# A change to a kernel

A Trainium2 kernel in raw Bass. Each change is traced through the code before it is run; then its result is given, and at the end why.

## The inputs

From the reference program:

~~~python
kernel_name = 'mk_recurrent_d1_jaxref_r8_f1a464'
_drawn_inputs = setup_inputs
def setup_inputs(seed: int=0):
    np.random.seed(seed)
    _w = jnp.asarray
    def _L0_attn_setup():
        import jax, jax.numpy as jnp
        import numpy as np
        HIDDEN = 256
        HEADS = 16
        HEAD_DIM = HIDDEN // HEADS
        NEG = -10000000000.0
        key = jax.random.key(seed)
        k1, k2, k3 = jax.random.split(key, 3)
        x = jax.random.normal(k1, (2, 256, HIDDEN), dtype=jnp.float32)
        w_qkv = jax.random.normal(k2, (HIDDEN, 3 * HIDDEN), dtype=jnp.float32) / np.sqrt(HIDDEN)
        w_out = jax.random.normal(k3, (HIDDEN, HIDDEN), dtype=jnp.float32) / np.sqrt(HIDDEN)
        return {'x': x, 'w_qkv': w_qkv, 'w_out': w_out}
    _L0_attn_in = _L0_attn_setup()
    def _L0_ffn_setup():
        import jax, jax.numpy as jnp
        import numpy as np
        N_BLOCKS = 6
        DIM = 256
        HIDDEN = 4 * DIM
        LN_EPS = 1e-05
        W_SCALE = 0.02
        def _block(x, w1, b1, w2, b2):
            h = jax.nn.gelu(jnp.einsum('bsd,hd->bsh', x, w1) + b1, approximate=False)
            return jnp.einsum('bsh,dh->bsd', h, w2) + b2 + x
        def _layernorm(x, g, b):
            mu = jnp.mean(x, axis=-1, keepdims=True)
            var = jnp.mean(jnp.square(x - mu), axis=-1, keepdims=True)
            return (x - mu) * jax.lax.rsqrt(var + LN_EPS) * g + b
        key = jax.random.key(seed)
        ks = jax.random.split(key, 4)
        x = jax.random.normal(ks[0], (4, 256, DIM), dtype=jnp.float32)
        W1 = jax.random.normal(ks[1], (N_BLOCKS, HIDDEN, DIM), dtype=jnp.float32) * W_SCALE
        B1 = jnp.zeros((N_BLOCKS, HIDDEN), dtype=jnp.float32)
        W2 = jax.random.normal(ks[2], (N_BLOCKS, DIM, HIDDEN), dtype=jnp.float32) * W_SCALE
        B2 = jnp.zeros((N_BLOCKS, DIM), dtype=jnp.float32)
        LN_G = jnp.ones((N_BLOCKS - 1, DIM), dtype=jnp.float32)
        LN_B = jnp.zeros((N_BLOCKS - 1, DIM), dtype=jnp.float32)
        return {'x': x, 'W1': W1, 'B1': B1, 'W2': W2, 'B2': B2, 'LN_G': LN_G, 'LN_B': LN_B}
    _L0_ffn_in = _L0_ffn_setup()
    _d = {'L0_attn_x': _L0_attn_in['x'], 'L0_attn_w_qkv': _L0_attn_in['w_qkv'], 'L0_attn_w_out': _L0_attn_in['w_out'], 'L0_ffn_W1': _L0_ffn_in['W1'], 'L0_ffn_B1': _L0_ffn_in['B1'], 'L0_ffn_W2': _L0_ffn_in['W2'], 'L0_ffn_B2': _L0_ffn_in['B2'], 'L0_ffn_LN_G': _L0_ffn_in['LN_G'], 'L0_ffn_LN_B': _L0_ffn_in['LN_B']}
    _x0 = _d['L0_attn_x']
    _d['L0_attn_x'] = jax.random.normal(jax.random.fold_in(jax.random.key(seed), 1), (4, 1024, 256), dtype=_x0.dtype)
    del _x0
    return _d
def setup_inputs(seed=0):
    import zlib
    import numpy as np
    out = dict(_drawn_inputs(seed))
    spreads = {'L0_ffn_B1': (0.0, 0.8),
     'L0_ffn_B2': (0.0, 0.363),
     'L0_ffn_LN_G': (1.0, 0.568),
     'L0_ffn_LN_B': (0.0, 0.443)}
    factors = {}
    for name, (base, spread) in spreads.items():
        noise = np.random.default_rng([zlib.crc32(name.encode()), seed]).standard_normal(out[name].shape)
        drawn = base * np.exp(spread * noise) if base else spread * noise
        out[name] = jnp.asarray(drawn.astype(out[name].dtype))
    for name, factor in factors.items():
        out[name] = (out[name] * factor).astype(out[name].dtype)
    return out
~~~

## The kernel

This version passes the check below. Parts that the changes do not touch are left out, as marked.

~~~python
from contextlib import ExitStack
import concourse.bass as bass
from concourse import mybir
F32 = mybir.dt.float32
F32R = mybir.dt.float32r
BF16 = mybir.dt.bfloat16
ALU = mybir.AluOpType
ACT = mybir.ActivationFunctionType
AX_X = mybir.AxisListType.X
P = 128
BATCH, SEQ, DIM = 4, 1024, 256
TOK = BATCH * SEQ
HEADS, HD = 16, 16
HALVES = DIM // P
GT = 512
TILES = GT // P
GROUPS = TOK // GT
# ... lines 18 to 20 left out
CH = HID // P
EPS = 1e-5
HG = 4
QT = SEQ // P
BANK = 512
PARTS = 2
STACK = 3 * HD
ROWS = STACK + PARTS
SIDE = P // 2
SPARE = SIDE - STACK
PAIR = 2
N_GROUPS = BATCH * HG
# ... lines 33 to 39 stand in the diff
NEG = -1.0e30
class Bufs:
    def __init__(self, nc, ctx):
        self.nc, self.ctx = nc, ctx
    def sb(self, name, shape, dt=F32):
        return self.ctx.enter_context(self.nc.sbuf_tensor(name, shape, dt))
    def ps(self, name, shape, dt=F32):
        return self.ctx.enter_context(self.nc.psum_tensor(name, shape, dt))
    def sem(self, name):
        return self.ctx.enter_context(self.nc.semaphore(name))
def max_pieces():
    def own(qt, c, col=0):
        return qt, qt // HG, c, P * (qt % HG + 1), col
    def far(qt, c):
        return qt, 0, c, BANK, 0
    both = range(PAIR)
    pieces = [[own(2, c), own(0, c, BANK - P)] for c in both] + [[own(1, c, BANK // 2 * c) for c in both]]
    pieces += [[own(3, c)] for c in both] + [[far(4, c)] for c in both]
    pieces += [[own(6, c), own(4, c, BANK - P)] for c in both] + [[far(5, c)] for c in both]
    pieces += [[own(5, c, BANK // 2 * c) for c in both]] + [[far(6, c)] for c in both]
    return pieces + [[far(7, c)] for c in both] + [[own(7, c)] for c in both]
PIECES = max_pieces()
# ... lines 62 to 64 left out
def lay_out_stacks(sp, scratch, ones, n, laid):
    bt, hg = divmod(n, HG)
    for to, src, order in ((scratch["sq"], scratch["q"], (0, 0, 1)), (scratch["sk"], scratch["k"], (0, 1, 0))):
        for side in range(2):
            first = HG * HD * hg + PAIR * HD * side
            for r, part in enumerate(order):
                rows = src[first:first + PAIR * HD, part, SEQ * bt:SEQ * (bt + 1)].rearrange("(c d) n -> d c n", d=HD)
                sp.dma_start(to[n, SIDE * side + r * HD:SIDE * side + (r + 1) * HD, :, :], rows).then_inc(laid, 16)
    for name, first, rows in (("sk", STACK, SPARE), ("sq", STACK, SPARE), ("sk", SIDE + STACK, PARTS)):
        to = scratch[name][n, first:first + rows, :, :].rearrange("a c (t q) -> a (c t) q", q=P)
        sp.dma_start(to, ones[0:rows].broadcast_to([rows, PAIR * QT, P])).then_inc(laid, 16)
LAYING = 2 * 2 * 3 + 3
def load_stacks(sp, scratch, to_q, to_k, n, loaded):
    for to, src in ((to_q, scratch["sq"]), (to_k, scratch["sk"])):
        for side in range(2):
            rows = slice(SIDE * side, SIDE * side + ROWS)
            sp.dma_start(to[rows, :, :].bitcast(F32), src[n, rows, :, :]).then_inc(loaded, 16)
def reload_k(sp, scratch, to_k, n, loaded):
    rows = slice(0, SIDE + STACK)
    sp.dma_start(to_k[rows, :, :].bitcast(F32), scratch["sk"][n, rows, :, :]).then_inc(loaded, 16)
def reload_q(sp, scratch, to_q, n, loaded):
    for rows in (slice(0, SIDE + STACK), slice(SIDE + STACK, SIDE + ROWS)):
        sp.dma_start(to_q[rows, :, :].bitcast(F32), scratch["sq"][n, rows, :, :]).then_inc(loaded, 16)
# ... lines 88 to 91 left out
def augment(nc, pool, keep, n):
    bt, hg = divmod(n, HG)
    pool.wait_ge(keep["v_loaded"][bt % 2], 16 * (bt // 2 + 1))
    values = keep["vb"][(AHEAD + bt) % 2][:, :, HG * HD * hg:HG * HD * (hg + 1)].rearrange("p t (h d) -> p t h d", d=HD)
    nc.gpsimd.tensor_copy(keep["va"][n % 2][:, :, :, 0:HD], values).then_inc(keep["v_ready"], 1)
class MaxSearch:
    def __init__(s, nc, b, scratch, keep, mx):
# ... lines 99 to 101 left out
        s.unused = b.sb("x_unused", [P, 2, 2, BANK], BF16)
        s.mx = [*mx, b.sb("x_mx1", [P, 2, HG, QT])]
        s.nm = b.sb("x_nm", [P, PARTS, HG * QT])
        s.nmt = b.sb("x_nmt", [PARTS * HG * QT, P])
        s.loaded = [b.sem(f"x_loaded{u}") for u in range(2)]
        s.done, s.maxed = b.sem("x_done"), b.sem("x_maxed")
        s.chain, s.nm_ready, s.stored = b.sem("x_chain"), b.sem("x_nm_ready"), b.sem("x_stored")
        s.visits = []
        for m in range(N_GROUPS):
# ... lines 111 to 114 left out
        s.visits.append((N_GROUPS - 1, NP))
        s.at = {visit: i for i, visit in enumerate(s.visits)}
    def load(s, sp, m):
        if m >= 2:
            sp.wait_ge(s.done, s.at[m - 2, NP - 1] + 1)
        rows = slice(0, SIDE + STACK)
        sp.dma_start(s.q[m % 2][rows, :, :].bitcast(F32), s.scratch["sq"][m, rows, :, :]).then_inc(s.loaded[m % 2], 16)
        sp.dma_start(s.k[m % 2][rows, :, :].bitcast(F32), s.scratch["sk"][m, rows, :, :]).then_inc(s.loaded[m % 2], 16)
    def store(s, sp, m):
        sp.wait_ge(s.maxed, 2 * s.at[m, NP] + 2)
        for part in range(PARTS):
            for side in range(2):
                first = part * HG * QT + side * PAIR * QT
                row = SIDE * side + STACK + part
                to = s.scratch["sq"][m, row:row + 1, :, :].rearrange("a c (t q) -> a (c t) q", q=P)
                sp.dma_start(to, s.nmt[first:first + PAIR * QT, :]).then_inc(s.stored, 16)
    def pe_visit(s, pe, s_ps, v, bufs):
        m, p = s.visits[v]
        before = 2 * (v - bufs + 1)
        if p == NP:
            pe.wait_ge(s.nm_ready, m + 1)
            pe.wait_ge(s.maxed, before)
            s.nc.tensor.transpose(s_ps[0:PARTS * HG * QT, 0, 0:P], s.nm[:].rearrange("p a m -> p (a m)"), s.ident[:]).then_inc(s.done, 1)
# ... lines 138 to 140 left out
        for part, (qt, half, c, keys, col) in enumerate(PIECES[p]):
            for side in range(2):
                if part == 0 and before > 0:
                    pe.wait_ge(s.maxed, before - 1 + side)
                rows = slice(SIDE * side, SIDE * side + STACK)
                i = s.nc.tensor.matmul(s_ps[:, side, col:col + keys], s.q[m % 2][rows, c, qt * P:(qt + 1) * P],
                                       s.k[m % 2][rows, c, half * BANK:half * BANK + keys], start=True, stop=True)
        i.then_inc(s.done, 1)
    def dve_visit(s, dve, s_ps, v):
        m, p = s.visits[v]
        dve.wait_ge(s.done, v + 1)
        if p == NP:
            if m:
                dve.wait_ge(s.stored, STORES * m)
            s.nc.vector.tensor_copy(s.nmt[:], s_ps[0:PARTS * HG * QT, 0, 0:P]).then_inc(s.maxed, 2)
            return
        mx = s.mx[m % 2]
        qt, half, c, keys, _ = PIECES[p][0]
        if qt // HG != half:
            s.nc.vector.reduce_max(mx[:, half, c::PAIR, qt], s_ps[:, :, 0:keys], AX_X).then_inc(s.maxed, 2)
        else:
            for side in range(2):
                for qt, half, c, keys, col in PIECES[p]:
                    h = PAIR * side + c
                    i = s.nc.vector.tensor_tensor_reduce(s.unused[:, v % 2, side, col:col + keys], s_ps[:, side, col:col + keys],
                                                         s.causal[:, BANK - keys:BANK], 1.0, NEG, ALU.add, ALU.max, mx[:, half, h:h + 1, qt])
# ... lines 167 to 169 left out
    def dve_negate(s, dve, m, step):
        mx, nc = s.mx[m % 2], s.nc
        flat = mx[:, 0, :, :].rearrange("p h t -> p (h t)")
        if step == 0:
            dve.wait_ge(s.maxed, 2 * s.at[m, NP - 1] + 2)
            nc.vector.tensor_tensor(mx[:, 0, :, QT // 2:QT], mx[:, 0, :, QT // 2:QT], mx[:, 1, :, QT // 2:QT], ALU.max).then_inc(s.chain, 1)
        elif step == 1:
            dve.wait_ge(s.chain, 2 * m + 1)
            nc.vector.tensor_scalar(s.nm[:, 0, :].bitcast(F32R), flat, -1.0, None, ALU.mult).then_inc(s.chain, 1)
        else:
            dve.wait_ge(s.chain, 2 * m + 2)
            nc.vector.scalar_tensor_tensor(s.nm[:, 1, :].bitcast(F32R), flat, -1.0, s.nm[:, 0, :], ALU.mult, ALU.subtract).then_inc(s.nm_ready, 1)
# ... lines 182 to 185 left out
def load_bias(sp, keep, b1, b2, i):
    loaded = keep["bias_loaded"][i % 2]
    sp.dma_start(keep["b1s"][i % 2][:], b1[i]).then_inc(loaded, 16)
    sp.dma_start(keep["b2s"][i % 2][:, 0, :], b2[i:i + 1, :].broadcast_to([P, DIM])).then_inc(loaded, 16)
# ... lines 190 to 192 left out
def low_piece(nc, keep, par, g):
    cols = slice(P * g, P * (g + 1))
    w1h, w1l, w2h, w2l = (keep[n][par] for n in ("w1h", "w1l", "w2h", "w2l"))
    nc.vector.tensor_tensor(w1l[:, :, cols], keep["raw1"][g % 2], w1h[:, :, cols].bitcast(F32), ALU.subtract)
    return nc.vector.tensor_tensor(w2l[:, g, :], keep["raw2"][g % 2], w2h[:, g, :].bitcast(F32), ALU.subtract)
def split_piece(nc, dve, keep, par, g, high, high_count):
    cols = slice(P * g, P * (g + 1))
    w1h, w1l, w2h, w2l = (keep[n][par] for n in ("w1h", "w1l", "w2h", "w2l"))
    raw1, raw2 = keep["raw1"][g % 2], keep["raw2"][g % 2]
    nc.vector.tensor_copy(w1h[:, :, cols], raw1)
    nc.vector.tensor_copy(w2h[:, g, :], raw2).then_inc(high, 1)
    dve.wait_ge(high, high_count)
    nc.vector.tensor_tensor(w1l[:, :, cols], raw1, w1h[:, :, cols].bitcast(F32), ALU.subtract)
# ... lines 206 to 209 left out
def store_part(sp, scratch, keep, g, m):
    rows = scratch["q" if m < 2 else "k"][P * (m % 2):P * (m % 2) + P]
    sp.dma_start(rows[:, :, GT * g:GT * (g + 1)], part_tile(keep, g % 2, m).bitcast(F32)).then_inc(keep["part_stored"][g % 2][m], 16)
def project(nc, x, wqkv, w1t, w2t, b1, b2, scratch, keep):
    xres, ident = keep["xres"], keep["ident"]
    with ExitStack() as ctx:
# ... lines 216 to 219 left out
        part = [[part_tile(keep, u, m) for m in range(4)] for u in range(2)]
# ... lines 221 to 229 left out
        w_loaded = [b.sem(f"p_w_loaded{part}") for part in range(3)]
        x_loaded = [b.sem(f"p_x_loaded{g}") for g in range(GROUPS)]
        x0_loaded = [b.sem(f"p_x0_loaded{part}") for part in range(2)]
# ... lines 233 to 244 left out
        FIRST = [slice(0, TILES // 2), slice(TILES // 2, TILES)]
        WCOLS = [slice(DIM * part, DIM * (part + 1)) for part in range(3)]
        block = ctx.enter_context(nc.Block())
        @block.sync
        def _(sp):
            xg = x.rearrange("(g j p) d -> g p j d", p=P, j=TILES)
            def load_x(g):
                sp.dma_start(xres[:, TILES * g:TILES * (g + 1), :], xg[g]).then_inc(x_loaded[g], 16)
            for part, tiles in enumerate(FIRST):
                sp.dma_start(xres[:, tiles, :], xg[0][:, tiles, :]).then_inc(x0_loaded[part], 16)
            for part, cols in enumerate(WCOLS):
                sp.dma_start(w_raw[:, :, cols], wqkv.rearrange("(c p) n -> p c n", p=P)[:, :, cols]).then_inc(w_loaded[part], 16)
# ... lines 257 to 262 left out
            def store_values(g):
                first = TILES * (g % 2)
                sp.dma_start(scratch["v"][g // 2, :, first:first + TILES, :], vout[g % 2][:]).then_inc(v_stored[g % 2], 16)
# ... lines 266 to 279 left out
        def _(pool):
# ... lines 281 to 288 left out
            diagonal = keep["causal"][:, BANK - P:BANK]
            nc.gpsimd.affine_select(out=diagonal, in_=diagonal, compare_op=ALU.is_ge, fill=NEG,
                                    base=0, pattern=[[-1, P]], channel_multiplier=1).then_inc(half_ready, 1)
            for u in range(2):
                nc.gpsimd.memset(keep["va"][u][:, :, :, HD:2 * HD], 1.0)
            for part, tiles in enumerate(FIRST):
                pool.wait_ge(var0_ready, part + 1)
# ... lines 296 to 300 left out
        def _(dve):
            def statistics(g):
                u = g % 2
                dve.wait_ge(x_loaded[g], 16)
# ... lines 305 to 312 left out
                nc.vector.tensor_scalar(var[u][:], mv[u][:, :, 1], EPS, None, ALU.add).then_inc(var_ready, 1)
            def norm(g):
                u = g % 2
                dve.wait_ge(rstd_ready, g)
                for j in range(TILES):
                    i = nc.vector.tensor_scalar(xres[:, TILES * g + j, :], xres[:, TILES * g + j, :], mv[u][:, j, 0:1],
                                                rstd[u][:, j:j + 1], ALU.subtract, ALU.mult)
# ... lines 320 to 325 left out
            def split_low(g, m):
                to = part[g % 2][m]
                dve.wait_ge(part0_done, 4 * g + m + 1)
                nc.vector.scalar_tensor_tensor(to[:, 1, :], qk_ps[m][:], 0.25 if m < 2 else 1.0,
                                               to[:, 0, :].bitcast(F32), ALU.mult, ALU.subtract).then_inc(part1_done, 1)
# ... lines 331 to 333 left out
            def statistics0(part):
                dve.wait_ge(x0_loaded[part], 16)
                for j in range(TILES)[FIRST[part]]:
                    i = nc.vector.bn_stats(stats[0][:, j, :], xres[:, j, :])
                i.then_inc(stats0_done, 1)
                dve.wait_ge(stats0_done, part + 1)
                for j in range(TILES)[FIRST[part]]:
                    i = nc.vector.bn_aggr(mv[0][:, j, :], stats[0][:, j, :])
                i.then_inc(mean0_done, 1)
                dve.wait_ge(mean0_done, part + 1)
                nc.vector.tensor_scalar(var[0][:, FIRST[part]], mv[0][:, FIRST[part], 1], EPS, None, ALU.add).then_inc(var0_ready, 1)
            def norm0(part):
                dve.wait_ge(rstd0_ready, part + 1)
                for j in range(TILES)[FIRST[part]]:
                    i = nc.vector.tensor_scalar(xres[:, j, :], xres[:, j, :], mv[0][:, j, 0:1], rstd[0][:, j:j + 1], ALU.subtract, ALU.mult)
                i.then_inc(normed0, 1)
            def split_w(part):
                cols = WCOLS[part]
                dve.wait_ge(w_high, part + 1)
                nc.vector.tensor_tensor(wl[:, :, cols], w_raw[:, :, cols], wh[:, :, cols].bitcast(F32), ALU.subtract).then_inc(w_split, 1)
# ... lines 354 to 378 left out
        def _(act):
# ... lines 380 to 384 left out
            def part0(g, m):
# ... lines 386 to 388 left out
                nc.scalar.activation(part[g % 2][m][:, 0, :], qk_ps[m][:], ACT.Copy,
# ... lines 390 to 395 left out
            def high_w(part):
                cols = WCOLS[part]
                act.wait_ge(w_loaded[part], 16)
                nc.scalar.activation(wh[:, :, cols], w_raw[:, :, cols], ACT.Copy).then_inc(w_high, 1)
# ... lines 400 to 416 left out
        def _(pe):
            pe.wait_ge(ident_ready, 2)
            def transpose0():
                for part, tiles in enumerate(FIRST):
                    pe.wait_ge(normed0, part + 1)
# ... lines 422 to 425 left out
            def transpose(g):
                pe.wait_ge(normed, g)
                pe.wait_ge(low_done, g)
                for c in range(HALVES):
                    for j in range(TILES):
                        i = nc.tensor.transpose(tr_ps[:, c, j * P:(j + 1) * P], xres[:, TILES * g + j, c * P:(c + 1) * P], ident[:])
                i.then_inc(transposed, 1)
            def queries_keys(g):
                u = g % 2
                for m in range(4):
# ... lines 436 to 439 left out
                    elif m == 2:
                        pe.wait_ge(w_split, 2)
                    cols = slice(P * m, P * m + P)
                    for c in range(HALVES):
                        for w, t in ((wh, gth), (wh, gtl), (wl, gth)):
                            i = nc.tensor.matmul(qk_ps[m][:], w[:, c, cols], t[u][:, c, :],
# ... lines 446 to 448 left out
            def values(g):
# ... lines 450 to 454 left out
                for j in range(TILES):
                    for c in range(HALVES):
                        for t, w in ((gth, wh), (gth, wl), (gtl, wh)):
                            first = c == 0 and t is gth and w is wh
                            i = nc.tensor.matmul(v_ps[:, j, :], t[u][:, c, j * P:(j + 1) * P],
                                                 w[:, c, 2 * DIM:3 * DIM], start=(first and j % 2 == 0),
                                                 stop=(c == HALVES - 1 and t is gtl), skip_group_check=True)
# ... lines 462 to 480 left out
def mlp(nc, w1t, w2t, b1, b2, ln_g, ln_b, scratch, keep, search):
# ... lines 482 to 488 left out
    def rows(t):
        first = TILES * ((t + GROUPS - 1) % GROUPS)
        return xres[:, first:first + TILES, :]
    with ExitStack() as ctx:
# ... lines 493 to 505 left out
        blocks, columns = keep["blocks"], keep["columns"]
        h_ps = [b.ps(f"m_h_ps{k}", [P, GT]) for k in range(2)]
        y_ps = b.ps("m_y_ps", [P, TILES, DIM])
        s_ps = [b.ps(f"m_s_ps{u}", [P, 2, BANK]) for u in range(2)]
# ... lines 510 to 518 left out
        turned, written, columns_loaded = b.sem("m_turned"), b.sem("m_written"), b.sem("m_columns_loaded")
# ... lines 520 to 533 left out
        def _(sp):
            def load_ln(i):
                sp.dma_start(lng[i % 2][:, 0, :], ln_g[i:i + 1, :].broadcast_to([P, DIM])).then_inc(ln_loaded[i % 2], 16)
                sp.dma_start(lnb[i % 2][:, 0, :], ln_b[i:i + 1, :].broadcast_to([P, DIM])).then_inc(ln_loaded[i % 2], 16)
            def write_rows(t):
                sp.wait_ge(turned, t)
                sp.dma_start(scratch["rows"][t % 2].rearrange("(p n) -> p n", p=P), blocks).then_inc(written, 16)
            def load_columns(t):
# ... lines 542 to 544 left out
                by_column = scratch["rows"][t % 2].rearrange("(a f b n) -> b f a n", a=P // BLOCK, f=BLOCK, b=P // BLOCK)
# ... lines 546 to 555 left out
            for t in range(1, SLOTS + 1):
# ... lines 557 to 576 left out
                for m in range(N_GROUPS):
                    if SLOT_OF.get(search.at[m, NP]) == t - 1:
                        search.store(sp, m)
                    if SLOT_OF.get(search.at[m, NP - 1]) == t - 1:
                        sp.wait_ge(keep["laid"], min(t, N_GROUPS) * LAYING * 16)
# ... lines 582 to 586 left out
                if t < N_GROUPS:
                    lay_out_stacks(sp, scratch, keep["ones"], t, keep["laid"])
                if t == N_GROUPS:
                    sp.wait_ge(keep["laid"], N_GROUPS * LAYING * 16)
                if t == LAST + 2:
                    sp.wait_ge(w2_done, 2 * CH * LAST)
                    for n in range(2):
                        sp.wait_ge(search.stored, STORES * (n + 1))
# ... lines 595 to 598 left out
        def _(pool):
            for t in range(SLOTS - 1):
# ... lines 601 to 604 left out
                nc.gpsimd.tensor_tensor(rows(t), rows(t), b2s[i % 2][:].broadcast_to([P, TILES, DIM]), ALU.add).then_inc(b2_added, 1)
                if t < NORMED:
# ... lines 607 to 609 left out
                    nc.gpsimd.tensor_tensor(rows(t), rows(t), lnb[i % 2][:].broadcast_to([P, TILES, DIM]), ALU.add).then_inc(x_ready, 1)
# ... lines 611 to 613 left out
        def _(act):
# ... lines 615 to 617 left out
            def centre(t):
                act.wait_ge(shift_ready, t + 1)
                for j in range(TILES):
                    i = nc.scalar.activation(rows(t)[:, j, :], rows(t)[:, j, :], ACT.Identity, bias=shift[:, j:j + 1], scale=rstd[:, j:j + 1])
                i.then_inc(centred, 1)
            def half_tanh(t):
# ... lines 624 to 628 left out
                nc.scalar.activation(keep["tanh"], rows(t), ACT.Tanh, scale=0.5).then_inc(tanh_done, 1)
# ... lines 630 to 652 left out
        def _(dve):
            def turn(t):
# ... lines 655 to 658 left out
                for c in range(HALVES):
                    to = blocks.rearrange("p (b c n) -> p c b n", c=HALVES, n=P)[:, c]
                    i = nc.vector.transpose(to, rows(t)[:, :, P * c:P * (c + 1)].rearrange("p j (b f) -> p b j f", f=BLOCK))
                i.then_inc(turned, 1)
# ... lines 663 to 665 left out
            def add_y(t, half):
                dve.wait_ge(w2_done, 2 * (CH * t + CH - 1) + 1 + half)
                xx = rows(t)[:, 2 * half:2 * half + 2, :]
                nc.vector.tensor_tensor(xx, y_ps[:, 2 * half:2 * half + 2, :], xx, ALU.add).then_inc(y_added, 1)
            def epilogue(t, k):
                xx = rows(t)
# ... lines 672 to 674 left out
                if t >= NORMED:
                    if k == 5:
                        dve.wait_ge(tanh_done, t - LAST + 1)
                        nc.vector.scalar_tensor_tensor(xx, keep["tanh"], 1.0, xx, ALU.add, ALU.mult).then_inc(gated, 1)
# ... lines 679 to 684 left out
                elif k == 5:
# ... lines 686 to 690 left out
                    nc.vector.tensor_scalar(var[:], mv[:, :, 1], EPS, None, ALU.add).then_inc(var_ready, 1)
                elif k == 6:
                    dve.wait_ge(rstd_ready, t + 1)
                    nc.vector.scalar_tensor_tensor(shift[:], mv[:, :, 0], -1.0, rstd[:], ALU.mult, ALU.mult).then_inc(shift_ready, 1)
                elif k == 7:
# ... lines 696 to 699 left out
                    nc.vector.tensor_tensor(xx, xx, lng[par][:].broadcast_to([P, TILES, DIM]), ALU.mult).then_inc(scaled, 1)
            turn(1)
            for n in range(CHUNKS):
# ... lines 703 to 717 left out
                for v in AT.get(n, ()):
# ... lines 719 to 721 left out
        def _(pe):
# ... lines 723 to 736 left out
            def down(n):
# ... lines 738 to 740 left out
                for j in range(TILES):
                    if k == 0 and t and j % 2 == 0:
                        pe.wait_ge(y_added, 2 * t - 1 + j // 2)
                    for h, w in ((hidh, w2h), (hidh, w2l), (hidl, w2h)):
                        m = nc.tensor.matmul(y_ps[:, j, :], h[n % 4][:, j * P:(j + 1) * P], w[par][:, k, :],
                                             start=(k == 0 and j % 2 == 0 and h is hidh and w is w2h),
                                             stop=(k == CH - 1 and h is hidl), skip_group_check=True)
                    if j % 2:
                        m.then_inc(w2_done, 1)
            for n in range(0, CHUNKS + 2, 2):
                if n < CHUNKS:
                    up(n)
                    up(n + 1)
                for v in AT.get(n, ()):
                    search.pe_visit(pe, s_ps[v % 2], v, 2)
                if n >= 2:
                    down(n - 2)
                    down(n - 1)
def attention_steps():
    def part(kt, col=0):
        half = kt // HG
        return half, kt, P * kt, BANK * (half + 1), col
# ... lines 763 to 769 stand in the diff
NU = 2 * NS
# ... lines 771 to 781 stand in the diff
def copied_at(n, half):
    return NS * n + LAST_STEP[half] + LATE
def output_schedule():
    stages, tiles = {}, {}
    def stage(at, n, half, name):
        stages.setdefault(at, []).append((n, half, name))
# ... lines 788 to 804 stand in the diff
def tiles_until(bank, at):
    return max((i + 1 for t, tiles in TILES_AT.items() for i, to in tiles if t < at and to == bank), default=0)
END = max(TILES_AT) + 5
def attend(nc, x, wout, out, scratch, keep, search):
    xres = keep["xres"]
    VISITS = range(search.at[AHEAD, 0], len(search.visits))
    AT = {}
    for v in VISITS:
        AT.setdefault((NS * (N_GROUPS - 2) - 2) * (v - VISITS[0]) // len(VISITS), []).append(v)
    with ExitStack() as ctx:
        b = Bufs(nc, ctx)
        qs, ks = stack_views(keep["sq"]), stack_views(keep["sk"])
        va = keep["va"]
        prob = [b.sb(f"a_prob{u}", [P, HG, BANK]) for u in range(BUFS)]
        turned = [b.sb(f"a_turned{half}", [P, NB, BLOCK]) for half in range(2)]
        inv = [b.sb(f"a_inv{half}", [P, NB, 1]) for half in range(2)]
        packed = [b.sb(f"a_packed{half}", [P, NB, BLOCK]) for half in range(2)]
        on = [[b.sb(f"a_on{half}{par}", [P, HALVES, BANK]) for par in range(2)] for half in range(2)]
        wo = b.sb("a_wo", [P, HALVES, DIM])
        xt = [b.sb(f"a_xt{c}", [P, 2, DIM]) for c in range(X_BUFS)]
        res = [b.sb(f"a_res{c}", [P, 2, DIM]) for c in range(PAIR_BUFS)]
        tanh = b.sb("a_tanh", [P, TILES, DIM])
        st_ps = [b.ps(f"a_st_ps{u}", [P, 2, BANK]) for u in range(2)]
        s_ps = b.ps("a_s_ps", [P, 2, BANK])
        o_ps = [b.ps(f"a_o_ps{u}", [P, BANK]) for u in range(2)]
        st_done, exp_done, masked, av_done = b.sem("a_st_done"), b.sem("a_exp_done"), b.sem("a_masked"), b.sem("a_av_done")
        o_copied = b.sem("a_o_copied")
        inverted, pack_done, joined = b.sem("a_inverted"), b.sem("a_pack_done"), b.sem("a_joined")
        wo_loaded = b.sem("a_wo_loaded")
        biased, tanh_done, gated = b.sem("a_biased"), b.sem("a_tanh_done"), b.sem("a_gated")
# ... lines 835 to 840 stand in the diff
                return st_ps[u // 2][:, u % 2, 0:DIM]
            return o_ps[u][:, 0:DIM] if kind == "o" else s_ps[:, u, 0:DIM]
        block = ctx.enter_context(nc.Block())
        @block.sync
        def _(sp):
            def load_x(p):
                c = p % X_BUFS
                if p >= X_BUFS:
                    sp.wait_ge(added, 2 * (p - X_BUFS) + 2)
                sp.dma_start(xt[c][:], x[2 * P * p:2 * P * (p + 1), :].rearrange("(t p) d -> p t d", p=P)).then_inc(x_loaded[c], 16)
            def store(p):
# ... lines 852 to 857 stand in the diff
                    sp.dma_start(wo[BLOCK * j + HD * g:BLOCK * j + HD * (g + 1), :, :], rows).then_inc(wo_loaded, 16)
            for p in range(X_BUFS):
                load_x(p)
            load_values(sp, scratch, keep, 1)
            searched = []
            for at in range(END):
                n, step = divmod(at, NS)
                for v in AT.get(at - 1, ()):
                    m, p = search.visits[v]
                    if p == NP:
                        search.store(sp, m)
                    if p == NP - 1 and m + 2 < N_GROUPS:
                        searched.append(m + 2)
                if step in (FOURS, NS - 2) and searched:
                    search.load(sp, searched.pop(0))
                if step in (0, 1) and n and n + 1 < N_GROUPS:
                    loaded = keep["qk_loaded"][(n + 1) % 2]
                    if step == 0:
                        sp.wait_ge(st_done, NU * n)
                        reload_k(sp, scratch, ks[(n + 1) % 2], n + 1, loaded)
                    else:
                        sp.wait_ge(search.stored, STORES * (n + 2))
                        reload_q(sp, scratch, qs[(n + 1) % 2], n + 1, loaded)
                if step == 3 and n:
                    bt = n // HG + 1
                    if n % HG == 0 and 2 <= bt < BATCH:
# ... lines 884 to 895 stand in the diff
                n, step = divmod(at, NS)
                for i, col in enumerate(DIAGONALS[step] if at < ALL else ()):
                    if i == 0:
                        pool.wait_ge(exp_done, NU * n + 2 * step + 2)
                    diag = prob[at % BUFS][:, :, col:col + P]
                    nc.gpsimd.affine_select(out=diag, in_=diag, compare_op=ALU.is_ge, fill=0.0, base=0,
                                            pattern=[[0, HG], [1, P]], channel_multiplier=-1).then_inc(masked, 1)
                if at == BIAS_AT:
                    last = xres[:, LAST_ROWS, :]
                    nc.gpsimd.tensor_tensor(last, last, keep["b2s"][(BLOCKS - 1) % 2][:].broadcast_to([P, TILES, DIM]), ALU.add).then_inc(biased, 1)
                if step == 5 and n and n + 1 < N_GROUPS:
                    pool.wait_ge(av_done, NS * n)
# ... lines 908 to 913 stand in the diff
        @block.scalar
        def _(act):
            for at in range(ALL):
                n, step = divmod(at, NS)
                for u in range(2):
                    act.wait_ge(st_done, NU * n + 2 * step + u + 1)
                    if u == 0 and at >= BUFS:
                        act.wait_ge(av_done, at - BUFS + 1)
                    by_side = prob[at % BUFS][:].rearrange("p (s c) n -> p s c n", s=2)
                    if step == FOURS:
                        to, scores = by_side[:, :, :, BANK // 2 * u:BANK // 2 * (u + 1)], st_ps[u][:].rearrange("p s (c n) -> p s c n", c=PAIR)
# ... lines 925 to 931 left out
        def _(dve):
            def turn_o(n, half):
                dve.wait_ge(av_done, NS * n + LAST_STEP[half] + 1)
                nc.vector.transpose(turned[half][:].rearrange("p c r -> p (c r)"), o_ps[half][:]).then_inc(o_copied, 1)
            def normalise(n, half):
                count = 2 * n + half + 1
                dve.wait_ge(o_copied, count)
                nc.vector.reciprocal(inv[half][:], turned[half][:, :, HD:HD + 1]).then_inc(inverted, 1)
                dve.wait_ge(inverted, count)
                nc.vector.tensor_tensor(packed[half][:, :, HD * (n % 2):HD * (n % 2 + 1)], turned[half][:, :, 0:HD],
                                        inv[half][:].broadcast_to([P, NB, HD]), ALU.mult).then_inc(pack_done, 1)
            def join(n, half):
                dve.wait_ge(pack_done, 2 * n + half + 1)
                nc.vector.transpose(on[half][n // HG % 2][:, n % HG // 2, :], packed[half][:].rearrange("p c r -> p (c r)")).then_inc(joined, 1)
            def mix(i, bank):
                c, t = i // 2 % PAIR_BUFS, i % 2
                dve.wait_ge(proj_done, i + 1)
                if i // 2 >= PAIR_BUFS:
                    dve.wait_ge(stored[c], 16 * (i // 2 // PAIR_BUFS))
# ... lines 951 to 956 stand in the diff
                    if v == VISITS[-2]:
                        for step in range(3):
# ... lines 959 to 965 stand in the diff
                        normalise(n, half)
                    if name == "join":
                        join(n, half)
                for i, bank in TILES_AT.get(at, ()):
                    mix(i, bank)
                if at == GATE_AT + 2:
                    last = xres[:, LAST_ROWS, :]
                    dve.wait_ge(tanh_done, 1)
                    nc.vector.scalar_tensor_tensor(last, tanh[:], 1.0, last, ALU.add, ALU.mult).then_inc(gated, 1)
        @block.tensor
        def _(pe):
            def scores(n, step, u):
                U = NU * n + 2 * step + u
                if U == NU * n:
                    pe.wait_ge(keep["qk_loaded"][n % 2], 16 * (LOADS + RELOADS * (n // 2)))
                if U >= 2:
                    pe.wait_ge(exp_done, U - 1)
                four = step == FOURS
                for _, kt, lo, hi, col in STEPS[step][u:u + 1] if four else STEPS[step]:
                    for c in range(PAIR) if four else (u,):
                        for side in range(2):
                            rows = slice(SIDE * side, SIDE * side + ROWS)
                            first = BANK // 2 * c if four else col
# ... lines 989 to 994 stand in the diff
                selected = SELECTS * n + sum(len(d) for d in DIAGONALS[:step])
                if not DIAGONALS[step]:
# ... lines 997 to 1002 stand in the diff
                        if tiles_until(("o", half), now):
                            pe.wait_ge(mixed, tiles_until(("o", half), now))
                    last = LAST_KEYS[half]
                    if P * kt == lo:
                        selected += 1
                        pe.wait_ge(masked, selected)
                    for j in range(HG):
                        i = nc.tensor.matmul(o_ps[half][2 * HD * j:2 * HD * (j + 1), lo - BANK * half:hi - BANK * half], va[n % 2][:, kt, j, :],
                                             prob[at % BUFS][:, j, col:col + hi - lo], start=(kt == 0), stop=(kt == last), skip_group_check=True)
                i.then_inc(av_done, 1)
# ... lines 1013 to 1019 stand in the diff
                kind, u = bank
                if kind == "o":
                    pe.wait_ge(o_copied, 2 * ((at - copied_at(0, 0)) // NS) + u + 1)
                elif kind == "s":
                    pe.wait_ge(search.maxed, 2 * len(search.visits))
                else:
                    pe.wait_ge(exp_done, NU * N_GROUPS)
                before = max((k for tiles in TILES_AT.values() for k, to in tiles if k < i and to == bank), default=None)
                if before is not None:
                    pe.wait_ge(mixed, before + 1)
                for c in range(HALVES):
                    for r in range(P // BLOCK):
                        rows = slice(BLOCK * r, BLOCK * (r + 1))
                        m = nc.tensor.matmul(tile_ps(bank)[rows, :], attended[:, c, P * j + BLOCK * r:P * j + BLOCK * (r + 1)], wo[:, c, :],
                                             start=(c == 0), stop=(c == HALVES - 1), skip_group_check=True)
                m.then_inc(proj_done, 1)
            def keep_awake():
                for j in range(HG):
                    nc.tensor.matmul(o_ps[0][2 * HD * j:2 * HD * (j + 1), :], va[0][:, 0, j, :], xres[:, 0:2, :], start=True, stop=True,
                                     skip_group_check=True)
            for at in range(END):
                n, step = divmod(at, NS)
                if at < ALL:
                    scores(n, step, 0)
# ... lines 1044 to 1049 stand in the diff
                    keep_awake()
                if 0 <= at - LATE < ALL:
# ... lines 1052 to 1059 stand in the diff
        "k": nc.dram_tensor("k_parts", [DIM, PARTS, TOK], F32, kind="Internal").ap(),
        "rows": [nc.dram_tensor(f"turned_rows{u}", [P * HALVES * GT], F32, kind="Internal").ap() for u in range(2)],
        "v": nc.dram_tensor("values", [BATCH, P, QT, DIM], F32, kind="Internal").ap(),
        "sq": nc.dram_tensor("q_stacks", [N_GROUPS, P, PAIR, SEQ], F32, kind="Internal").ap(),
        "sk": nc.dram_tensor("k_stacks", [N_GROUPS, P, PAIR, SEQ], F32, kind="Internal").ap(),
    }
    with ExitStack() as ctx:
        b = Bufs(nc, ctx)
        mhalf = b.sb("mhalf", [P, TILES])
        mx = [b.sb("x_mx0", [P, 2, HG, QT])]
        b2s = [b.sb(f"m_b2s{u}", [P, 1, DIM]) for u in range(2)]
        apart = [b.sb(f"apart{u}", [P, PAIR * SEQ], F32R) for u in range(2)]
        shared = [b.sb(f"shared{n}", [P, HALVES * HID], F32R) for n in range(4)]
        keep = {
            "ident": b.sb("ident", [P, P]), "mhalf": mhalf, "causal": b.sb("causal", [P, BANK]),
# ... lines 1075 to 1078 left out
            "blocks": apart[1][:, 0:HALVES * GT].bitcast(F32),
# ... lines 1080 to 1082 left out
            "va": [b.sb(f"va{u}", [P, QT, HG, 2 * HD]) for u in range(2)],
# ... lines 1084 to 1109 left out
def kernel(L0_attn_x, L0_attn_w_qkv, L0_attn_w_out, L0_ffn_W1, L0_ffn_B1, L0_ffn_W2, L0_ffn_B2, L0_ffn_LN_G, L0_ffn_LN_B):
# ... lines 1111 to 1130 left out
    return r.results[0]["out"].reshape(BATCH, SEQ, DIM)
~~~

## The check

Each version is built for the chip and then run in the instruction-level simulator with its race detector on. The run must end, and the outputs must be finite and agree with the reference within bounds. A version can fail by a data race, a semaphore race, a deadlock, NaN or inf, wrong values, a read of memory that it has not written, or a refusal by the build. The simulator fills memory that was never written with NaN and refuses most reads of bytes that still belong to an earlier tile.

## Change 1, to the kernel above

~~~diff
--- before.py
+++ after.py
@@ -33,7 +33,7 @@
 AHEAD = 10
 LOADS = 4
 RELOADS = 3
-PAIR_BUFS = 3
+PAIR_BUFS = 4
 X_BUFS = QT // PAIR
 BLOCK = 2 * HD
 NB = BANK // BLOCK
@@ -763,7 +763,7 @@
     def far(kt):
         return 1, kt, BANK, 2 * BANK, 0
     return [[part(0)], [part(1), part(3, BANK - P)], [far(0)], [part(2), part(6, BANK // 2)],
-            [far(1)], [far(2)], [far(3)], [part(4)], [part(5), part(7, BANK - P)]]
+            [far(1)], [part(4)], [part(5), part(7, BANK - P)], [far(2)], [far(3)]]
 STEPS = attention_steps()
 NS = len(STEPS)
 FOURS = 3
@@ -771,11 +771,13 @@
 LAST_STEP = [FOURS, NS - 1]
 DIAGONALS = [[col for half, kt, lo, _, col in parts if P * kt == lo] for parts in STEPS]
 SELECTS = sum(len(d) for d in DIAGONALS)
-LAST_KEYS = (2, 7)
+LAST_KEYS = (2, 3)
 BUFS = 3
 LATE = 2
 ALL = NS * N_GROUPS
 N_TILES = TOK // P
+RESTING = ALL - 18
+LAST_PAIR = N_TILES // 2 - 1
 GATE_AT = 2 * NS
 BIAS_AT = 4
 LAST_ROWS = slice(TOK // P - 2 * TILES, TOK // P - TILES)
@@ -788,17 +790,22 @@
     for n in range(N_GROUPS):
         for half in range(2):
             at = copied_at(n, half)
+            if at >= ALL + LATE - 1:
+                continue
             stage(at + 1, n, half, "norm")
             if n % 2:
                 stage(at + 2, n, half, "join")
     for i in range(N_TILES):
         batch, k = divmod(i, QT)
-        if batch < BATCH - 1:
+        if batch < BATCH - 2:
             group, window = HG * (batch + 1) + k // 3, k % 3
             at, bank = NS * group + copied_at(0, 0) + 2 * (window + 1), ("o", window // 2)
+        elif batch < BATCH - 1:
+            at, bank = RESTING + 2 * k, ("s", k % 2)
+        elif k < 2:
+            at, bank = ALL - 2 + k, ("s", k)
         else:
-            at = copied_at(N_GROUPS - 1, 1) + (3 + k if k else -1)
-            bank = (("s", 0), ("s", 1), ("st", 0), ("st", 1), ("st", 2), ("st", 3), ("s", 0), ("s", 1))[k]
+            at, bank = ALL + LATE + k // 2 - 1, (("s", 0), ("s", 1), ("st", 0), ("st", 1), ("st", 2), ("st", 3))[k - 2]
         tiles.setdefault(at, []).append((i, bank))
     return stages, tiles
 STAGES_AT, TILES_AT = output_schedule()
@@ -835,6 +842,8 @@
         proj_done, mixed, added = b.sem("a_proj_done"), b.sem("a_mixed"), b.sem("a_added")
         x_loaded = [b.sem(f"a_x_loaded{c}") for c in range(X_BUFS)]
         stored = [b.sem(f"a_stored{c}") for c in range(PAIR_BUFS)]
+        last_av, last_turned, last_inverted = b.sem("a_last_av"), b.sem("a_last_turned"), b.sem("a_last_inverted")
+        last_packed, last_joined, last_added = b.sem("a_last_packed"), b.sem("a_last_joined"), b.sem("a_last_added")
         def tile_ps(bank):
             kind, u = bank
             if kind == "st":
@@ -852,6 +861,10 @@
                 c = p % PAIR_BUFS
                 sp.wait_ge(added, 2 * p + 2)
                 sp.dma_start(out[2 * P * p:2 * P * (p + 1), :].rearrange("(t p) d -> p t d", p=P), res[c][:]).then_inc(stored[c], 16)
+            def store_last(t):
+                first = P * (2 * LAST_PAIR + t)
+                sp.wait_ge(last_added, t + 1)
+                sp.dma_start(out[first:first + P, :], res[LAST_PAIR % PAIR_BUFS][:, t, :]).then_inc(stored[LAST_PAIR % PAIR_BUFS], 16)
             for j in range(HG):
                 for g in range(2):
                     rows = wout.rearrange("(c p) n -> p c n", p=P)[HG * HD * g + HD * j:HG * HD * g + HD * (j + 1), :, :]
@@ -884,12 +897,14 @@
                         sp.wait_ge(keep["v_ready"], n)
                         load_values(sp, scratch, keep, bt)
                 for i, _ in TILES_AT.get(at - 3, ()):
-                    if i % 2:
+                    if i // 2 == LAST_PAIR:
+                        store_last(i % 2)
+                    elif i % 2:
                         store(i // 2)
                         if i // 2 + X_BUFS < N_TILES // 2:
                             load_x(i // 2 + X_BUFS)
             for c in range(PAIR_BUFS):
-                sp.wait_ge(stored[c], 16 * len(range(c, N_TILES // 2, PAIR_BUFS)))
+                sp.wait_ge(stored[c], 16 * (len(range(c, N_TILES // 2, PAIR_BUFS)) + (c == LAST_PAIR % PAIR_BUFS)))
         @block.gpsimd
         def _(pool):
             for at in range(END):
@@ -908,6 +923,8 @@
                     augment(nc, pool, keep, n + 1)
                 for i, _ in TILES_AT.get(at - 1, ()):
                     c, u, t = i // 2 % PAIR_BUFS, i // 2 % X_BUFS, i % 2
+                    if i // 2 == LAST_PAIR:
+                        continue
                     pool.wait_ge(mixed, i + 1)
                     pool.wait_ge(x_loaded[u], 16 * (i // 2 // X_BUFS + 1))
                     nc.gpsimd.tensor_tensor(res[c][:, t, :], res[c][:, t, :], xt[u][:, t, :], ALU.add).then_inc(added, 1)
@@ -951,6 +968,23 @@
                 if i == LAST_ROWS.start:
                     dve.wait_ge(gated, 1)
                 nc.vector.scalar_tensor_tensor(res[c][:, t, :], tile_ps(bank), 0.5, xres[:, i, :], ALU.mult, ALU.mult).then_inc(mixed, 1)
+                if i // 2 == LAST_PAIR:
+                    u = LAST_PAIR % X_BUFS
+                    dve.wait_ge(x_loaded[u], 16 * (LAST_PAIR // X_BUFS + 1))
+                    dve.wait_ge(mixed, i + 1)
+                    nc.vector.tensor_tensor(res[c][:, t, :], res[c][:, t, :], xt[u][:, t, :], ALU.add).then_inc(last_added, 1)
+            def last_rows(part):
+                n, blocks, cols = N_GROUPS - 1, slice(NB // 2 * part, NB // 2 * (part + 1)), slice(BANK // 2 * part, BANK // 2 * (part + 1))
+                rows = turned[1][:, blocks, :]
+                dve.wait_ge(last_av, part + 1)
+                nc.vector.transpose(rows.rearrange("p c r -> p (c r)"), o_ps[1][:, cols]).then_inc(last_turned, 1)
+                dve.wait_ge(last_turned, part + 1)
+                nc.vector.reciprocal(inv[1][:, blocks, :], rows[:, :, HD:HD + 1]).then_inc(last_inverted, 1)
+                dve.wait_ge(last_inverted, part + 1)
+                nc.vector.tensor_tensor(packed[1][:, blocks, HD * (n % 2):HD * (n % 2 + 1)], rows[:, :, 0:HD],
+                                        inv[1][:, blocks, :].broadcast_to([P, NB // 2, HD]), ALU.mult).then_inc(last_packed, 1)
+                dve.wait_ge(last_packed, part + 1)
+                nc.vector.transpose(on[1][n // HG % 2][:, n % HG // 2, cols], packed[1][:, blocks, :].rearrange("p c r -> p (c r)")).then_inc(last_joined, 1)
             for at in range(END):
                 for v in AT.get(at, ()):
                     search.dve_visit(dve, s_ps, v)
@@ -959,7 +993,10 @@
                             search.dve_negate(dve, N_GROUPS - 1, step)
                 for half in range(2):
                     n, left = divmod(at - LATE - LAST_STEP[half], NS)
-                    if left == 0 and 0 <= n < N_GROUPS:
+                    if at == ALL + LATE - 1 and half:
+                        for part in range(2):
+                            last_rows(part)
+                    elif left == 0 and 0 <= n < N_GROUPS:
                         turn_o(n, half)
                 for n, half, name in STAGES_AT.get(at, ()):
                     if name == "norm":
@@ -989,6 +1026,14 @@
                             i = nc.tensor.matmul(st_ps[u][:, side, first:first + hi - lo], ks[n % 2][rows, c, kt * P:(kt + 1) * P],
                                                  qs[n % 2][rows, c, lo:hi], start=True, stop=True)
                 i.then_inc(st_done, 1)
+            def last_values(at):
+                n, (_, kt, _, _, col) = N_GROUPS - 1, STEPS[NS - 1][0]
+                for part in range(2):
+                    cols = slice(BANK // 2 * part, BANK // 2 * (part + 1))
+                    for j in range(HG):
+                        i = nc.tensor.matmul(o_ps[1][2 * HD * j:2 * HD * (j + 1), cols], va[n % 2][:, kt, j, :], prob[at % BUFS][:, j, cols],
+                                             start=False, stop=True, skip_group_check=True)
+                    i.then_inc(last_av, 1)
             def values(at):
                 n, step = divmod(at, NS)
                 now = at + LATE
@@ -997,6 +1042,9 @@
                     pe.wait_ge(exp_done, NU * n + 2 * step + 2)
                 if step == 0:
                     pe.wait_ge(keep["v_ready"], n + 1)
+                if at == ALL - 1:
+                    last_values(at)
+                    return
                 for half, kt, lo, hi, col in STEPS[step]:
                     if kt == 0 and n:
                         pe.wait_ge(o_copied, 2 * n + half - 1)
@@ -1013,7 +1061,10 @@
             def project_tile(i, bank, at):
                 half, j = i % QT // TILES, i % TILES
                 attended = on[half][i // QT % 2]
-                if j == 0:
+                if i // QT == BATCH - 1 and half:
+                    if j % 2 == 0:
+                        pe.wait_ge(last_joined, j // 2 + 1)
+                elif j == 0:
                     pe.wait_ge(joined, HG * (i // QT) + HG - 1 + half)
                 if i == 0:
                     pe.wait_ge(wo_loaded, 16 * 2 * HG)
@@ -1044,6 +1095,9 @@
                 visits = AT.get(at, ())
                 for v in visits[0:1]:
                     search.pe_visit(pe, s_ps, v, 1)
+                if RESTING <= at < ALL:
+                    for i, bank in TILES_AT.get(at, ()):
+                        project_tile(i, bank, at)
                 if at < ALL:
                     scores(n, step, 1)
                 if at < LATE:
@@ -1052,8 +1106,9 @@
                     values(at - LATE)
                 for v in visits[1:]:
                     search.pe_visit(pe, s_ps, v, 1)
-                for i, bank in TILES_AT.get(at, ()):
-                    project_tile(i, bank, at)
+                if not RESTING <= at < ALL:
+                    for i, bank in TILES_AT.get(at, ()):
+                        project_tile(i, bank, at)
 def gated_block(nc, x, wqkv, wout, w1t, b1, w2t, b2, ln_g, ln_b, out):
     scratch = {
         "q": nc.dram_tensor("q_parts", [DIM, PARTS, TOK], F32, kind="Internal").ap(),
~~~

### Trace

1. The diff in order.
 - `PAIR_BUFS` goes from 3 to 4: one more `a_res` buffer and one more `a_stored` semaphore.
 - `attention_steps` puts `part(4)` and `part(5), part(7)` at steps 5 and 6, and `far(2)`, `far(3)` at 7 and 8; `LAST_KEYS` becomes (2, 3).
 - `RESTING` and `LAST_PAIR` are new; the stages of the last half are skipped and the tiles of batches 2 and 3 are rescheduled.
 - Six `last_*` semaphores, `store_last`, new `stored` totals, and a Pool skip of the last pair.
 - DVE: an add inside `mix`, and `last_rows` in two parts, replacing `turn_o(15, 1)`.
 - PE: `last_values` in two parts over `o_ps[1]`, waits on `last_joined`, and a moved `project_tile`.

2. Step order. NS = 9, ALL = 144, LAST_STEP = [3, 8]. Half 1 now sees kt 0, 6, 1, 4, 5, 7, 2, 3. `start=(kt == 0)` covers all 512 columns at step 2, and the last key is 3, which agrees with `LAST_KEYS`. Half 0 still sees 0, 1, 3, 2. DIAGONALS is [0], [0,384], [], [0,256], [], [0], [0,384], [], []. Pool masks and PE's `selected` both derive from it, and steps 7 and 8 take the `exp_done` wait in `values`. The order is consistent.

3. Can step 5's Pool mask and `augment` block one another? At 9n+5 Pool masks first, then waits `av_done` 9n, which PE raises with values(9n-1) at iteration 9n+1. No cycle appears.

4. Batch 2 tiles 16 to 23. They run at 126, 128, ..., 140 on banks s0 and s1 alternately. The largest search visit slot is below 9*14-2 = 124, and PE waits `search.maxed, 2 * len(search.visits)`. Their `joined` counts are 11 and 12; group 11 half 1 joins at 99+8+2+2 = 111. They read `on[..][0]`, while batch 3 joins write `on[..][1]`. For tile 18, PE waits mixed >= 17, supplied by mix(16) at 126. Closed.

5. Tiles 24 and 25 at 142 and 143. PE waits joined >= 15 between the two score calls. The join of (15, 0) is at 140+2 = 142; it needs `turn_o(15, 0)`, which needs av_done 139 from values(138), issued by PE at 140. Earlier mixes on DVE wait for projections only up to iteration 140, and for stores of earlier pairs. No deadlock. The other banks are free: tiles 26 and 27 use s0 and s1 at 146, 28 to 31 use st0 to st3 at 147 and 148, after exp_done NU*16. END is 153, so SP's at-3 reaches 148+3 = 151.

6. Output buffers. LAST_PAIR = 15 and c = 3. mix(30) waits stored[3] >= 48, which pairs 3, 7 and 11 provide. `store_last(0)` follows last_added 1, so it cannot have helped meet 48 at that first wait; mix(31)'s wait at 48 is already met. The final total is 3*16+2*16 = 80, equal to 16*(4+1). load_x(15) follows store(11) and added 24; the DVE add waits x_loaded[3] >= 64 and mixed >= i+1. Pool's skipped pair removes only `added` 31 and 32, which nobody now waits for. The extra `res` buffer adds 2 KiB per partition; a total cannot be formed from the printed lines.

7. Missing increments. `last_values` does not raise `av_done`, leaving 143. The act wait reaches at most 144-3 = 141, and Pool's reaches 9*14 = 126. `o_copied` ends at 31 and `pack_done` at 31; the skipped stages at copied_at(15,1) = 145 are exactly the ones that needed 32. `joined` ends at 15, and half 1 of batch 3 uses `last_joined` instead. Counts close.

8. Data flow within `last_rows`. Part 0 transposes columns 0:256 into turned blocks 0:8, then reciprocal, multiply and transpose to `on[1][1][:, 1, 0:256]`, each behind its own semaphore. Does `packed[1]` hold group 14's half, visibly to DVE? normalise(14,1) is pack_done 30, and join(15,0) already waited for 31. Channel half c=0 comes from joined 14, below the 15 PE waited for. Tiles 28 and 29 read columns 0:256 after last_joined 1; 30 and 31 read 256:512 after last_joined 2. Values would be right if the reads are clean.

9. PSUM ownership in the split. `o_ps` is `b.ps(f"a_o_ps{u}", [P, BANK])`: 512 fp32, 2048 bytes, one bank per partition. PE at iteration 145 runs `last_values(143)`: four matmuls to `o_ps[1][32j:32j+32, 0:256]`, the last with last_av += 1, then at once four matmuls to `o_ps[1][32j:32j+32, 256:512]`. There is no wait between the parts. Is part 1 held off while DVE reads part 0?

10. DVE runs `dve.wait_ge(last_av, part + 1)` with part = 0, so value 1 releases `nc.vector.transpose(..., o_ps[1][:, cols])` with cols 0:256 over all 128 partitions. PE does not wait for `last_turned`, and DVE does not wait for last_av 2 before this read. The PE writes of columns 256:512 and the DVE read of columns 0:256 are therefore unordered, in all four quadrants of the same bank. The Trainium skill's PSUM page says that two engines on one bank and quadrant at once collide even at disjoint columns, TensorE write against VectorE read included, and that the guard must be by bank. Disjoint columns do not close this.

11. Does an older wait cover it? The half-wise handover in `add_y` splits `y_ps` at tile 2, that is 2*256*4 = 2048 bytes, a bank border; `pe_visit` splits by side, also a bank each. Here the cut is at 1024 bytes, inside a bank. The previous form waited for all half 1 matmuls through `av_done` before `turn_o`. That wait is gone for this group.

12. Weighing. Counts, schedule, buffers and accumulation order all close. The open item is the unordered PE write and DVE read in the bank of `o_ps[1]`, present on each schedule since PE issues part 1 directly behind the increment. The forecast is a PSUM bank conflict reported as a data race; the remaining doubt is whether the check judges by bank or by bytes.

Verdict before the run: it fails with a data race (chance of passing: 27 in 100).

### Result

The version failed with a data race.

~~~text
PsumBankConflict: PSUM bank conflict (core 0): DVE READ(a_o_ps1) and the earlier PE WRITE(a_o_ps1) both use PSUM bank 7, partitions 0-31, and nothing orders them: the earlier instruction is PE instruction #9925 and engine DVE is only synchronized with PE instructions through #9924.
Prior Instruction I-21359 :  PE Matmult out=[dt.float32@a_o_ps1_set+256:[[512, 32], [1, 256]]] in=[dt.float32@a_prob2_set+256:[[2048, 128], [1, 256]], dt.float32@va1_set+384:[[1024, 128], [1, 32]]] start_tensor_calc=False stop_tensor_calc=True tile_size=(128, 32) tile_position=(0, 0) 
Current Instruction I-18417 : DVE StreamTranspose wait:S[a_last_av]>=1 out=[dt.float32@a_turned1_set:[[512, 128], [1, 256]]] in=[dt.float32@a_o_ps1_set:[[512, 128], [1, 256]]]  update:S[a_last_turned]++1
~~~

## Trying a fix

Step 10 found it: PE #9925, writing `a_o_ps1_set+256` in bank 7, is the first matmul of part 1; `S[a_last_av]>=1` orders I-18417 only through #9924. The first transpose needs count 2; part-wise normalising, joining and projecting can stay.

~~~diff
--- before.py
+++ after.py
@@ -977,5 +977,5 @@
                 n, blocks, cols = N_GROUPS - 1, slice(NB // 2 * part, NB // 2 * (part + 1)), slice(BANK // 2 * part, BANK // 2 * (part + 1))
                 rows = turned[1][:, blocks, :]
-                dve.wait_ge(last_av, part + 1)
+                dve.wait_ge(last_av, 2)
                 nc.vector.transpose(rows.rearrange("p c r -> p (c r)"), o_ps[1][:, cols]).then_inc(last_turned, 1)
                 dve.wait_ge(last_turned, part + 1)
~~~

Count 2 is raised by the last matmul of part 1, so both transposes follow every write to `o_ps[1]`, and no later projection uses that bank. PE has no wait between its two parts, so the larger count cannot block it. The waits on `last_turned`, `last_joined` and `stored` keep their counts. The remaining risk is a fault in the closing tiles, which the earlier stop hid; their printed counts close. Chance of passing: 88 in 100.

The patched version passed the check.

The pass bears out count 2 in the simulator; the patched version was not run on a chip. The patch cures the fault: both transposes of `last_rows` now follow every write to `o_ps[1]`. It gives up the overlap of the first transpose with part 1 of `last_values`, but keeps the part-wise `last_joined` handover to the projection. The first increment of `last_av` now releases nothing by itself.

## Why change 1 failed

The rule is that two engines must not use one PSUM bank and 32-partition quadrant with nothing ordering them, even at disjoint columns. It comes from the Trainium skill's PSUM page. Before the change, `turn_o(15, 1)` waited for `av_done` 144, raised after every write to the bank.

A chip would be harmed too if the accesses overlap: the same page gives a `PSUM_COLLISION` error, status 1004, and mostly wrong data for a colliding reader. Not run on a chip.

The trace in hindsight. The trace's forecast was right. Steps 9 and 10 decided it, and step 11 rightly set the 1024-byte cut apart from the bank-wide handovers in `add_y` and `pe_visit`. The doubt in step 12, "whether the check judges by bank or by bytes", is settled: the message reports a conflict by bank although the columns are disjoint. The patched version keeps the new schedule and ran to its end with `av_done` at 143, which supports step 7. Step 6 left the space total open; the build did not refuse it.

To carry over. When a PSUM result is handed from one engine to another in pieces, check that the pieces lie in different 2 KiB banks or in different 32-partition quadrants, or that waits order the two engines' accesses to a shared bank and quadrant, in either order, and not only those to the same columns.
